# A change to a kernel

A Trainium2 kernel in Tile for eight cores. Each change is traced through the code before it is run; then its result is given, and at the end why.

## The inputs

From the reference program:

~~~python
kernel_name = 'mk_seq_preln_d1_jaxref_r8_8e1583'
~~~

The reference program's inputs, by name, type and shape, before any split over the cores:

~~~text
L0_attn_x: bfloat16 [16, 256, 128]
L0_attn_Wq: bfloat16 [128, 128]
L0_attn_bq: bfloat16 [128]
L0_attn_Wk: bfloat16 [128, 128]
L0_attn_bk: bfloat16 [128]
L0_attn_Wv: bfloat16 [128, 128]
L0_attn_bv: bfloat16 [128]
L0_attn_Wo: bfloat16 [128, 128]
L0_attn_bo: bfloat16 [128]
L0_ffn_Wg: bfloat16 [128, 8]
L0_ffn_Ws1: bfloat16 [128, 256]
L0_ffn_Ws3: bfloat16 [128, 256]
L0_ffn_Ws2: bfloat16 [256, 128]
L0_ffn_We1: bfloat16 [8, 128, 256]
L0_ffn_We3: bfloat16 [8, 128, 256]
L0_ffn_We2: bfloat16 [8, 256, 128]
~~~

## The kernel

This version passes the check below.

~~~python
import numpy as np
from concourse import mybir
BF = mybir.dt.bfloat16
HF = mybir.dt.float16
F32 = mybir.dt.float32
ACT = mybir.ActivationFunctionType
OP = mybir.AluOpType
ET = mybir.EngineType
H, DH, S, D, FF, E = 16, 8, 256, 128, 256, 8
SCALE = 1.0 / float(np.sqrt(DH))
def input_shard_spec():
    return {"L0_attn_x": (("core_a", "core_b", "hbm"), None, None)}
def _constants():
    p = np.arange(128)
    t = np.arange(2)
    pos = (2 * p[None, :] + t[:, None]).reshape(-1).astype(np.float32)
    inv = (1.0 / 10000.0 ** (np.arange(0, DH, 2, dtype=np.float32) / DH)).astype(np.float32)
    pair = (p % 8) // 2
    freq = np.where(pair % 2 == 0, inv[0], inv[2]).astype(np.float32)
    ang = freq[:, None] * pos[None, :]
    sign = np.where(p % 2 == 0, -1.0, 1.0).astype(np.float32)
    mask = np.zeros((128, 4), np.float32)
    mask[p, (p % 32) // 8] = 1.0
    return np.concatenate([np.eye(128, dtype=np.float32), mask, np.cos(ang), np.sin(ang) * sign[:, None]],
                          axis=1).astype(np.float16)
def kernel(tc, ins, outs):
    nc = tc.nc
    V, A, G, T, SP = nc.vector, nc.scalar, nc.gpsimd, nc.tensor, nc.sync
    x = ins["L0_attn_x"]
    out = outs[0]
    cb_d = nc.inline_tensor(_constants(), name="cb_tab")
    with tc.sbuf_pool(name="const", bufs=1) as cp, tc.sbuf_pool(name="work", bufs=2) as wp, \
            tc.psum_pool(name="pM", bufs=2) as pM, tc.psum_pool(name="pA", bufs=1) as pA:
        order_ = tc.manual_schedule(engines={ET.PE, ET.Activation, ET.DVE, ET.Pool, ET.SP})
        order_.__enter__()
        xs = cp.tile([128, 2, 2, 128], BF, name="xs")
        cb = cp.tile([128, 132], HF, name="cb")
        rope = cp.tile([128, 2, 256], HF, name="rope")
        W = {n: cp.tile([128, 128], BF, name="W" + n) for n in "qkvo"}
        brow = cp.tile([128, 4, 128], BF, name="brow")
        Wg = cp.tile([128, 8], BF, name="Wg")
        W1 = cp.tile([128, 9, 256], BF, name="W1")
        W3 = cp.tile([128, 9, 256], BF, name="W3")
        W2 = cp.tile([128, 9, 2, 128], BF, name="W2")
        def ldx(s):
            SP.dma_start(out=xs[:, s], in_=x[s, :, :].rearrange("(p t) d -> p t d", t=2))
        def ldw(n):
            SP.dma_start(out=W[n][:], in_=ins["L0_attn_W" + n][:, :])
        ldx(0)
        SP.dma_start(out=cb[:], in_=cb_d[:, 0:132])
        ldw("k")
        ldw("q")
        SP.dma_start(out=rope[:].rearrange("p a b -> p (a b)"), in_=cb_d[:, 132:644])
        ldw("v")
        ldx(1)
        ident = cb[:, 0:128]
        warm = cp.tile([128, 128], BF, name="warm")
        tiny = cp.tile([128, 4], F32, name="tiny")
        eps = cp.tile([128, 1], F32, name="eps")
        ones = cp.tile([128, 256], HF, name="ones")
        mhalf = cp.tile([128, 2], F32, name="mhalf")
        va = cp.tile([128, 2, 2, 16, 9], HF, name="va")
        mask = cp.tile([128, 4, 256], HF, name="mask")
        Wsw = {n: cp.tile([128, 128], BF, name="Wsw" + n) for n in "kq"}
        bsw = cp.tile([128, 2, 128], BF, name="bsw")
        G.memset(brow[:, 0:2], 0.0)
        V.memset(brow[:, 2:4], 0.0)
        for i, n in enumerate("kq"):
            G.dma_start(out=brow[0:1, i], in_=ins["L0_attn_b" + n][:].unsqueeze(0))
        SP.dma_start(out=brow[0:1, 2], in_=ins["L0_attn_bv"][:].unsqueeze(0))
        ldw("o")
        SP.dma_start(out=brow[0:1, 3], in_=ins["L0_attn_bo"][:].unsqueeze(0))
        SP.dma_start(out=Wg[:], in_=ins["L0_ffn_Wg"][:, :])
        SP.dma_start(out=W1[:, 8], in_=ins["L0_ffn_Ws1"][:, :])
        SP.dma_start(out=W3[:, 8], in_=ins["L0_ffn_Ws3"][:, :])
        SP.dma_start(out=W2[:, 8], in_=ins["L0_ffn_Ws2"][:, :].rearrange("(p c) d -> p c d", c=2))
        for h in range(2):
            es = slice(4 * h, 4 * h + 4)
            SP.dma_start(out=W1[:, es], in_=ins["L0_ffn_We1"][es].rearrange("e d f -> d e f"))
            SP.dma_start(out=W3[:, es], in_=ins["L0_ffn_We3"][es].rearrange("e d f -> d e f"))
            SP.dma_start(out=W2[:, es], in_=ins["L0_ffn_We2"][es].rearrange("e (p c) d -> p e c d", c=2))
        V.memset(warm[:], 0.0)
        V.memset(tiny[:], 1.0)
        V.memset(eps[:], 1e-5)
        V.memset(bsw[:], 0.0)
        V.memset(ones[:], 1.0)
        V.memset(mhalf[:], -0.5)
        V.memset(va[:, :, :, :, 8], 1.0)
        A.activation(tiny[:, 2:3], tiny[:, 0:1], ACT.Sqrt)
        def swap_w(n, eng):
            d2 = Wsw[n][:].rearrange("p (a b) -> p a b", b=2)
            s2 = W[n][:].rearrange("p (a b) -> p a b", b=2)
            for b in range(2):
                eng.tensor_copy(d2[:, :, b], s2[:, :, 1 - b])
        bd = bsw[0:1].rearrange("p i (a b) -> p i a b", b=2)
        bs = brow[0:1, 0:2].rearrange("p i (a b) -> p i a b", b=2)
        for b in range(2):
            G.tensor_copy(bd[:, :, :, b], bs[:, :, :, 1 - b])
        swap_w("k", G)
        G.tensor_copy(mask[:], cb[:, 128:132].unsqueeze(2).to_broadcast([128, 4, 256]))
        def pm(name="pm"):
            return pM.tile([128, 512], F32, name="pm")
        warm4 = warm[:].unsqueeze(1).to_broadcast([128, 4, 128])
        gt = [cp.tile([128, 2, 16], F32, name="gt%d" % s) for s in range(2)]
        rp = [cp.tile([128, 2, 8], F32, name="rp%d" % s) for s in range(2)]
        def warmup(n):
            wps = pm()
            for _ in range(n):
                T.matmul(wps[:], warm[:], warm4, start=True, stop=True)
        warmup(6)
        acc = [pA.tile([128, 512], F32, name="acc%d" % s) for s in range(2)]
        xn = [cp.tile([128, 2, 128], HF, name="xn%d" % s) for s in range(2)]
        xnT = [cp.tile([128, 256], HF, name="xnT%d" % s) for s in range(2)]
        rot = {n: [cp.tile([128, 256], HF, name="rot%s%d" % (n, s)) for s in range(2)] for n in "kq"}
        qz = [cp.tile([128, 16, 256], HF, name="qz%d" % s) for s in range(2)]
        V.memset(qz[0][:, 0:4], 0.0)
        mv1 = [cp.tile([128, 2, 2], F32, name="mv1%d" % s) for s in range(2)]
        rs1 = [cp.tile([128, 2], F32, name="rs1%d" % s) for s in range(2)]
        def stats1(s):
            mv, rs = mv1[s], rs1[s]
            st = wp.tile([128, 2, 6], F32, name="st1")
            for t in range(2):
                V.bn_stats(st[:, t], xs[:, s, t])
            for t in range(2):
                V.bn_aggr(mv[:, t], st[:, t])
            if s == 0:
                sd = wp.tile([128, 2], F32, name="sd")
                A.activation(sd[:], mv[:, :, 1], ACT.Sqrt, bias=eps[:])
                A.activation(tiny[:, 3:4], tiny[:, 0:1], ACT.Exp)
                V.reciprocal(rs[:], sd[:])
            else:
                ve = wp.tile([128, 2], F32, name="ve")
                V.tensor_scalar(ve[:], mv[:, :, 1], 1e-5, None, OP.add)
                G.tensor_tensor(rs[:], ve[:], mhalf[:], OP.pow)
        def norm1(s):
            for t in range(2):
                V.tensor_scalar(xn[s][:, t], xs[:, s, t], mv1[s][:, t, 0:1], rs1[s][:, t:t + 1], OP.subtract, OP.mult)
        def trans(src, dst, eng=None):
            p = pm()
            pb = p[:].bitcast(HF)
            for t in range(2):
                T.transpose(pb[:, t * 128:(t + 1) * 128], src(t), ident)
            if eng is A:
                A.copy(dst[:], pb[:, 0:256])
            else:
                V.tensor_copy(dst[:], pb[:, 0:256])
        def xT(s):
            trans(lambda t: xn[s][:, t], xnT[s])
        pp = {}
        def proj_b(n):
            i = "kq".index(n)
            p = pp[n, 0] = acc[1 - i]
            T.matmul(p[:, 0:256], brow[:, i], ones[:], start=True, stop=False, skip_group_check=True)
        def proj_s(n):
            T.matmul(pp[n, 0][:, 256:512], bsw[:, "kq".index(n)], ones[:], start=False, stop=False,
                     skip_group_check=True)
        def proj_w(n, s):
            if s:
                pp[n, s] = pm()
            p = pp[n, s]
            T.matmul(p[:, 0:256], W[n][:], xnT[s][:], start=bool(s), stop=True, skip_group_check=True)
            T.matmul(p[:, 256:512], Wsw[n][:], xnT[s][:], start=False, stop=True, skip_group_check=True)
        bcol = cp.tile([128, 4], F32, name="bcol")
        bvc = cp.tile([128, 1], BF, name="bvc")
        bo2 = cp.tile([128, 128], HF, name="bo2")
        G.memset(bo2[:], 0.0)
        def bias_cols():
            p = pm()
            rows = [brow[:, 0], bsw[:, 0], brow[:, 1], bsw[:, 1], brow[:, 2]]
            for j, r in enumerate(rows):
                T.matmul(p[:, j:j + 1], r, ones[:, 0:1], start=(j == 0), stop=True, skip_group_check=True)
            V.tensor_copy(bcol[:], p[:, 0:4])
            V.tensor_copy(bvc[:], p[:, 4:5])
        def bias_out():
            p = pm()
            T.matmul(p[0:1, 0:128], bvc[:], W["o"][:], start=True, stop=False, skip_group_check=True)
            T.matmul(p[0:1, 0:128], ones[:, 0:1], brow[:, 3], start=False, stop=True, skip_group_check=True)
            V.tensor_copy(bo2[0:1], p[0:1, 0:128])
        rr = {}
        kc = cp.tile([128, 512], HF, name="kc")
        def ropem(n, s, a, b):
            if (n, s) not in rr:
                rr[n, s] = wp.tile([128, 2, 256], HF, name="r")
            r = rr[n, s]
            if s:
                for h in range(2):
                    V.scalar_tensor_tensor(r[:, h, a:b], pp[n, s][:, 256 * h + a:256 * h + b],
                                           bcol[:, 2 * "kq".index(n) + h:2 * "kq".index(n) + h + 1],
                                           rope[:, h, a:b], OP.add, OP.mult)
                return
            pv_ = (kc if n == "k" else pp[n, s])[:].rearrange("p (h c) -> p h c", h=2)
            V.tensor_tensor(r[:, :, a:b], pv_[:, :, a:b], rope[:, :, a:b], OP.mult)
        def ropea(n, s, a, b):
            r = rr[n, s]
            V.tensor_tensor(rot[n][s][:, a:b], r[:, 0, a:b], r[:, 1, a:b], OP.add)
        def qgroup(s, g, a=0, n=4, eng=None):
            r = slice(32 * g, 32 * g + 32)
            (eng or V).tensor_tensor(qz[s][r, 4 * g + a:4 * g + a + n],
                                     rot["q"][s][r].unsqueeze(1).to_broadcast([32, n, 256]), mask[r, a:a + n], OP.mult)
        def vproj(s, eng=None):
            p = pm()
            for t in range(2):
                o = p[:, t * 128:(t + 1) * 128]
                T.matmul(o, xnT[s][:, t * 128:(t + 1) * 128], W["v"][:], start=(t == 0), stop=True,
                         skip_group_check=True)
            (A.copy if eng is A else V.tensor_copy)(
                va[:, s, :, :, 0:8], p[:, 0:256].rearrange("p (t h e) -> p t h e", t=2, h=16))
        oT = [cp.tile([128, 256], HF, name="oT%d" % s) for s in range(2)]
        xn2T = [cp.tile([128, 256], HF, name="xn2T%d" % s) for s in range(2)]
        xw = [cp.tile([128, 9, 256], BF, name="xw%d" % s) for s in range(2)]
        o_ = [cp.tile([128, 2, 16, 8], HF, name="o%d" % s) for s in range(2)]
        xn2 = [cp.tile([128, 2, 128], HF, name="xn2%d" % s) for s in range(2)]
        w = [cp.tile([128, 2, 8], HF, name="w%d" % s) for s in range(2)]
        wT = [cp.tile([16, 128], HF, name="wT%d" % s) for s in range(2)]
        wd = [nc.dram_tensor("wd%d" % s, [16, 128], HF) for s in range(2)]
        wB = [cp.tile([128, 2, 8, 128], HF, name="wB%d" % s) for s in range(2)]
        outsb = cp.tile([128, 2, 2, 128], BF, name="outsb")
        every = [cp.tile([128, 8, n], BF, name="every%d" % i) for i, n in enumerate((256, 128, 128))]
        pv = [acc[s][:, 0:288].rearrange("p (t h e) -> p t h e", t=2, h=16) for s in range(2)]
        st2 = {}
        def resid(p, s, t, first, stop):
            T.matmul(p, ident, xs[:, s, t], start=first, stop=False, skip_group_check=True)
            T.matmul(p, ones[:, 0:128], bo2[:], start=False, stop=False, skip_group_check=True)
            T.matmul(p, oT[s][:, t * 128:(t + 1) * 128], W["o"][:], start=False, stop=stop, skip_group_check=True)
        def m_rec(s):
            rc = wp.tile([128, 2, 16], F32, name="rc")
            V.reciprocal(rc[:], pv[s][:, :, :, 8])
            st2["rc", s] = rc
        def m_norm(s):
            rc = st2["rc", s]
            V.tensor_tensor(o_[s][:], pv[s][:, :, :, 0:8], rc[:].unsqueeze(3).to_broadcast([128, 2, 16, 8]),
                            OP.mult)
        def m_oT(s, eng=None):
            trans(lambda t: o_[s][:, t].rearrange("p h e -> p (h e)"), oT[s], eng)
        y_ = {}
        def m_wo(s):
            if s == 0:
                y_["all"] = pA.tile([128, 2, 2, 128], F32, name="acc0")
            y_[s] = y_["all"][:, s]
            for t in range(2):
                resid(y_[s][:, t], s, t, s + t == 0, True)
        def m_stats(s):
            p = y_[s].rearrange("p t d -> p (t d)")
            mv = wp.tile([128, 2, 2], F32, name="mv2")
            st = wp.tile([128, 2, 6], F32, name="st2")
            for t in range(2):
                V.bn_stats(st[:, t], p[:, t * 128:(t + 1) * 128])
            for t in range(2):
                V.bn_aggr(mv[:, t], st[:, t])
            ve = wp.tile([128, 2], F32, name="ve")
            V.tensor_scalar(ve[:], mv[:, :, 1], 1e-5, None, OP.add)
            rs = wp.tile([128, 2], F32, name="rs2")
            G.tensor_tensor(rs[:], ve[:], mhalf[:], OP.pow)
            st2["mv", s] = (mv, rs)
        def m_xn2(s):
            p = y_[s].rearrange("p t d -> p (t d)")
            mv, rs = st2["mv", s]
            if s == 1:
                nm = wp.tile([128, 2], F32, name="nm")
                V.scalar_tensor_tensor(nm[:], mv[:, :, 0], -1.0, rs[:], OP.mult, OP.mult)
                for t in range(2):
                    A.activation(xn2[s][:, t], p[:, t * 128:(t + 1) * 128], ACT.Identity, bias=nm[:, t:t + 1],
                                 scale=rs[:, t:t + 1])
                return
            for t in range(2):
                V.tensor_scalar(xn2[s][:, t], p[:, t * 128:(t + 1) * 128], mv[:, t, 0:1], rs[:, t:t + 1],
                                OP.subtract, OP.mult)
        def m_x2T(s, eng=None):
            trans(lambda t: xn2[s][:, t], xn2T[s], eng)
            V.tensor_scalar(xw[s][:, 8], xn2T[s][:], 1.0 / 3.0, None, OP.mult)
        def m_gate(s):
            pg = pm()
            for t in range(2):
                T.matmul(pg[:, t * 8:(t + 1) * 8], xn2T[s][:, t * 128:(t + 1) * 128], Wg[:],
                         start=(t == 0), stop=True, skip_group_check=True)
            st2["g", s] = pg
        def m_top2(s):
            m_top2a(s)
            m_top2b(s)
            m_top2c(s)
        def m_top2a(s):
            pg = st2["g", s]
            g8 = gt[s][:, :, 0:8]
            if s == 0:
                eg = wp.tile([128, 16], F32, name="eg")
                A.activation(eg[:], pg[:, 0:16], ACT.Exp, scale=-1.0)
                e1 = wp.tile([128, 16], F32, name="e1")
                V.tensor_scalar(e1[:], eg[:], 1.0, None, OP.add)
                V.reciprocal(g8, e1[:].rearrange("p (t e) -> p t e", t=2))
            else:
                z0 = wp.tile([128, 16], F32, name="z0")
                V.tensor_scalar(z0[:], pg[:, 0:16], 1e-20, None, OP.is_lt)
                z = wp.tile([128, 16], F32, name="eg")
                V.scalar_tensor_tensor(z[:], pg[:, 0:16], -1e-20, z0[:], OP.is_gt, OP.mult)
                x1 = wp.tile([128, 16], F32, name="e1")
                V.scalar_tensor_tensor(x1[:], z[:], 2e-20, pg[:, 0:16], OP.mult, OP.add)
                sg = wp.tile([128, 16], F32, name="sg")
                A.activation(sg[:], x1[:], ACT.Silu)
                st2["x", s] = (sg, x1)
        def m_top2b(s):
            g8 = gt[s][:, :, 0:8]
            if s == 1:
                sg, x1 = st2["x", s]
                rx = wp.tile([128, 16], F32, name="rx")
                V.reciprocal(rx[:], x1[:])
                V.tensor_tensor(g8, sg[:].rearrange("p (t e) -> p t e", t=2),
                                rx[:].rearrange("p (t e) -> p t e", t=2), OP.mult)
            m8 = wp.tile([128, 2, 8], F32, name="m8")
            for t in range(2):
                V.max(m8[:, t], gt[s][:, t, 0:8])
            st2["m", s] = m8
        def m_top2c(s):
            g8 = gt[s][:, :, 0:8]
            m8 = st2["m", s]
            V.tensor_copy(rp[s][:, :, 0:2], m8[:, :, 0:2])
            den = wp.tile([128, 2], F32, name="den")
            V.tensor_tensor(den[:], m8[:, :, 0], m8[:, :, 1], OP.add)
            rep = wp.tile([128, 2, 16], F32, name="rep")
            for t in range(2):
                V.match_replace(rep[:, t], rp[s][:, t], gt[s][:, t], 0.0)
            df = wp.tile([128, 2, 8], F32, name="df")
            V.tensor_tensor(df[:], g8, rep[:, :, 0:8], OP.subtract)
            rd = wp.tile([128, 2], F32, name="rd")
            V.reciprocal(rd[:], den[:])
            V.scalar_tensor_tensor(w[s][:], df[:], 1.0 / 3.0, rd[:].unsqueeze(2).to_broadcast([128, 2, 8]),
                                   OP.mult, OP.mult)
        def m_wT(s):
            p = pm()
            pb = p[:].bitcast(HF)
            T.transpose(pb[0:16, 0:128], w[s][:].rearrange("p t e -> p (t e)"), ident)
            V.tensor_copy(wT[s][:], pb[0:16, 0:128])
            SP.dma_start(out=wd[s][:, :], in_=wT[s][:])
            SP.dma_start(out=wB[s][:].rearrange("p t e n -> p (t e n)"),
                         in_=wd[s][:, :].flatten().unsqueeze(0).to_broadcast([128, 2048]))
        def x_pool(s, e0, e1, eng):
            for t in range(2):
                eng.tensor_tensor(xw[s][:, e0:e1, t * 128:(t + 1) * 128], wB[s][:, t, e0:e1],
                                  xn2T[s][:, t * 128:(t + 1) * 128].unsqueeze(1).to_broadcast([128, e1 - e0, 128]),
                                  OP.mult)
        def m_xw(s, ep):
            pw = (pM if ep == 0 else pA).tile([128, 2, 256], F32, name="pm" if ep == 0 else "acc1")
            for ei in range(2):
                for t in range(2):
                    e = 2 * ep + ei
                    T.matmul(pw[:, ei, t * 128:(t + 1) * 128], w[s][:, t, e:e + 1].to_broadcast([128, 128]),
                             ident, start=True, stop=True, skip_group_check=True)
            V.tensor_tensor(xw[s][:, 2 * ep:2 * ep + 2], pw[:],
                            xn2T[s][:].unsqueeze(1).to_broadcast([128, 2, 256]), OP.mult)
        def m_xq(s, t, e0):
            pw = (pM if e0 == 0 else pA).tile([128, 4, 128], F32, name="pm" if e0 == 0 else "acc1")
            for ei in range(4):
                T.matmul(pw[:, ei], w[s][:, t, e0 + ei:e0 + ei + 1].to_broadcast([128, 128]), ident,
                         start=True, stop=True, skip_group_check=True)
            n = slice(t * 128, (t + 1) * 128)
            V.tensor_tensor(xw[s][:, e0:e0 + 4, n], pw[:], xn2T[s][:, n].unsqueeze(1).to_broadcast([128, 4, 128]),
                            OP.mult)
        stats1(0)
        norm1(0)
        proj_b("k")
        proj_b("q")
        warmup(1)
        xT(0)
        swap_w("q", V)
        G.memset(qz[0][:, 4:8], 0.0)
        stats1(1)
        for g in range(2, 4):
            G.memset(qz[0][:, 4 * g:4 * g + 4], 0.0)
        for g in range(4):
            G.memset(qz[1][:, 4 * g:4 * g + 4], 0.0)
        for s in range(2):
            for i in range(8):
                G.memset(gt[s][:, :, 8 + i:9 + i], -1.0 - i)
                if i < 6:
                    G.memset(rp[s][:, :, 2 + i:3 + i], -1.0 - i)
        proj_s("k")
        proj_s("q")
        warmup(1)
        proj_w("k", 0)
        proj_w("q", 0)
        A.copy(kc[:], pp["k", 0][:])
        ropem("q", 0, 0, 256)
        ropem("k", 0, 0, 128)
        ropea("q", 0, 0, 256)
        ropea("k", 0, 0, 128)
        qgroup(0, 0, 0, 2)
        qgroup(0, 0, 2, 2)
        ropem("k", 0, 128, 256)
        ropea("k", 0, 128, 256)
        qgroup(0, 1)
        norm1(1)
        qgroup(0, 2)
        vproj(0, A)
        warmup(5)
        units = [(s, kt, list(range(4 * g, 4 * g + 4))) for s in range(2) for g in range(4) for kt in range(2)]
        with tc.psum_pool(name="pS", bufs=2) as pS:
            ps_ = {}
            pe_ = {}
            def score(i):
                s, kt, hs = units[i]
                ps = pS.tile([128, 4, 256], F32, name="ps")
                ks = slice(kt * 128, (kt + 1) * 128)
                for a in range(2):
                    h = hs[2 * a]
                    T.matmul(ps[:, 2 * a:2 * a + 2], rot["k"][s][:, ks], qz[s][:, h:h + 2], start=True, stop=True)
                ps_[i] = ps
            def expo(i):
                pe = wp.tile([128, 4, 256], BF, name="pe", bufs=3)
                for a in (0, 2) if i == 0 else (0,):
                    b = a + 2 if i == 0 else 4
                    A.activation(pe[:, a:b], ps_[i][:, a:b], ACT.Exp, scale=SCALE)
                pe_[i] = pe
            def pvmm(i):
                s, kt, hs = units[i]
                for a, h in enumerate(hs):
                    for qt in range(2):
                        T.matmul(pv[s][:, qt, h], pe_[i][:, a, qt * 128:(qt + 1) * 128],
                                 va[:, s, kt, h], start=(i % 8 == 0 and a + qt == 0),
                                 stop=(kt == 1), skip_group_check=True)
            pre = {}
            extra = {
                0: [lambda: xT(1), bias_cols, lambda: qgroup(0, 3)],
                1: [lambda: proj_w("k", 1), lambda: ropem("k", 1, 0, 256), lambda: ropea("k", 1, 0, 256)],
                2: [lambda: proj_w("q", 1), lambda: ropem("q", 1, 0, 256), lambda: ropea("q", 1, 0, 256)],
                3: [lambda: vproj(1), lambda: qgroup(1, 0), lambda: qgroup(1, 2, eng=G)],
                4: [bias_out, lambda: qgroup(1, 1)],
                8: [lambda: m_rec(0), lambda: m_norm(0)],
                9: [lambda: m_oT(0), lambda: qgroup(1, 3)],
                10: [lambda: m_wo(0), lambda: m_stats(0)],
                11: [lambda: m_xn2(0)],
                13: [lambda: m_x2T(0)],
                14: [lambda: m_gate(0), lambda: warmup(2)],
                15: [lambda: m_top2(0)],
            }
            score(0)
            score(1)
            for i in range(16):
                expo(i)
                for f in pre.get(i, ()):
                    f()
                if i + 2 < 16:
                    score(i + 2)
                if i > 0:
                    pvmm(i - 1)
                for f in extra.get(i, ()):
                    f()
            pvmm(15)
        A.activation(tiny[:, 2:3], tiny[:, 0:1], ACT.Silu)
        order_.__exit__(None, None, None)
        order_ = tc.manual_schedule(engines={ET.Pool, ET.SP})
        order_.__enter__()
        order = [(0, 0, 256, (e,)) for e in (8, 0, 1, 2, 3, 4, 5, 6, 7)]
        order += [(1, 0, 256, (8,))]
        for t in range(2):
            order += [(1, t * 128, 128, es) for es in ((0, 1), (2, 3), (4, 5), (6, 7))]
        NU = len(order)
        h1_, h3_, h_ = {}, {}, {}
        with tc.psum_pool(name="pH", bufs=2) as pH:
            def fill(i, Wt, src, name):
                s, n0, nt, es = order[i]
                p = pH.tile([128, 512], F32, name=name)
                v = p[:, 0:len(es) * 2 * nt].rearrange("p (e c n) -> p e c n", e=len(es), c=2)
                for ei, e in enumerate(es):
                    for c in range(2):
                        T.matmul(v[:, ei, c], Wt[:, e].rearrange("p (m c) -> p c m", c=2)[:, c],
                                 src(s, e)[:, n0:n0 + nt], start=True, stop=True, skip_group_check=True)
                return p
            def fill1(i):
                h1_[i] = fill(i, W1, lambda s, e: xn2T[s], "h1")
            def fill3(i):
                h3_[i] = fill(i, W3, lambda s, e: xw[s][:, e], "h3")
            def act(i):
                s, n0, nt, es = order[i]
                n = len(es) * 2 * nt
                sl = wp.tile([128, 512], BF, name="sl", bufs=3)
                A.activation(sl[:, 0:n], h1_[i][:, 0:n], ACT.Silu)
                h = wp.tile([128, 512], BF, name="h", bufs=3)
                src = h3_[i]
                if i in (3, 5, 7, 10, 12):
                    src = wp.tile([128, 512], BF, name="h3c")
                    A.copy(src[:, 0:n], h3_[i][:, 0:n])
                V.tensor_tensor(h[:, 0:n], src[:, 0:n], sl[:, 0:n], OP.mult)
                h_[i] = h[:, 0:n].rearrange("p (e c n) -> p e c n", e=len(es), c=2)
            def ymm(i):
                s, n0, nt, es = order[i]
                for t in range(nt // 128):
                    tt = n0 // 128 + t
                    for ei, e in enumerate(es):
                        for c in range(2):
                            T.matmul(y_[s][:, tt], h_[i][:, ei, c, t * 128:(t + 1) * 128], W2[:, e, c],
                                     start=False, stop=(e == 7 and c == 1), skip_group_check=True)
            def send(k):
                s, t0, nt = ((0, 0, 2), (1, 0, 1), (1, 1, 1))[k]
                A.copy(outsb[:, s, t0:t0 + nt], y_[s][:, t0:t0 + nt])
                with tc.collective(replica_groups=[list(range(8))], shared_outs=[every[k][:]], sems=1) as cc:
                    (recv,) = cc.sems
                    inc = cc.remote_dma_broadcast_einops(
                        every[k][:], outsb[:, s, t0:t0 + nt].rearrange("p t d -> p (t d)"), remote_sem=recv,
                        repeat="R p f -> S p R f")
                    cc.wait_inc(recv, inc, acquire=[every[k][:]])
                o = out[:, :, :].rearrange("(r s) (p t) d -> s p r t d", s=2, t=2)[s]
                SP.dma_start(out=o[:, :, t0:t0 + nt], in_=every[k][:].rearrange("p r (t d) -> p r t d", t=nt))
            hb = {
                0: [lambda: m_xw(0, 1)],
                1: [lambda: m_xw(0, 2)],
                6: [lambda: m_xq(1, 0, 0)],
                8: [lambda: m_xq(1, 0, 4)],
                9: [lambda: send(0)],
                10: [lambda: m_xq(1, 1, 0)],
                12: [lambda: m_xq(1, 1, 4)],
                14: [lambda: send(1)],
            }
            m_rec(1)
            m_norm(1)
            m_oT(1, A)
            m_xw(0, 0)
            m_wo(1)
            m_stats(1)
            m_wT(0)
            m_xn2(1)
            m_x2T(1, A)
            m_gate(1)
            m_top2(1)
            x_pool(0, 6, 8, G)
            fill1(0)
            fill3(0)
            fill1(1)
            fill3(1)
            for i in range(NU):
                act(i)
                if i > 0:
                    ymm(i - 1)
                if i + 2 < NU:
                    fill1(i + 2)
                for f in hb.get(i, ()):
                    f()
                if i + 2 < NU:
                    fill3(i + 2)
            ymm(NU - 1)
            send(2)
        order_.__exit__(None, None, None)
~~~

## The check

Each version is built for the chip and then run in the instruction-level simulator with its race detector on. The run must end, and the outputs must be finite and agree with the reference within bounds. A version can fail by a data race, a semaphore race, a deadlock, NaN or inf, wrong values, a read of memory that it has not written, or a refusal by the build. The simulator fills memory that was never written with NaN and refuses most reads of bytes that still belong to an earlier tile. Tile gives a tile its slot at its first write; tiles of one tag take their slots in the order in which the code first writes them, while other ready work may be reordered; a deadlock over slots is found when the kernel is built. The race detector takes semaphore waits and drains, with what follows from them, as order. Queue order serves between TensorE's matmuls and transposes, except in the row-tile case below; on another engine it does not order a compute instruction's write after an earlier compute instruction's read, whatever the distance. It also counts as data races, when nothing orders them, two engines on one PSUM bank and 32-partition quadrant, reads included; two matmuls from different row tiles of one tiling mode into one bank and quadrant; and two Pool instructions in which different Q7 cores both read or both write the same 16 partitions, the cores being counted from each operand's start partition. A wait on an engine's compute instruction covers its earlier compute instructions. Most reads of SBUF or PSUM bytes last written under another tensor's name are refused, padding included.

## Change 1, to the kernel above

~~~diff
--- before.py
+++ after.py
@@ -6,6 +6,7 @@
 ACT = mybir.ActivationFunctionType
 OP = mybir.AluOpType
 ET = mybir.EngineType
+AX = mybir.AxisListType
 H, DH, S, D, FF, E = 16, 8, 256, 128, 256, 8
 SCALE = 1.0 / float(np.sqrt(DH))
 def input_shard_spec():
@@ -222,24 +223,38 @@
             T.matmul(p, ident, xs[:, s, t], start=first, stop=False, skip_group_check=True)
             T.matmul(p, ones[:, 0:128], bo2[:], start=False, stop=False, skip_group_check=True)
             T.matmul(p, oT[s][:, t * 128:(t + 1) * 128], W["o"][:], start=False, stop=stop, skip_group_check=True)
-        def m_rec(s):
-            rc = wp.tile([128, 2, 16], F32, name="rc")
-            V.reciprocal(rc[:], pv[s][:, :, :, 8])
-            st2["rc", s] = rc
-        def m_norm(s):
-            rc = st2["rc", s]
-            V.tensor_tensor(o_[s][:], pv[s][:, :, :, 0:8], rc[:].unsqueeze(3).to_broadcast([128, 2, 16, 8]),
+        rcs = [cp.tile([128, 2, 16], F32, name="rc%d" % s) for s in range(2)]
+        okc = cp.tile([128, 2, 32], HF, name="okc")
+        flag = cp.tile([1, 1], mybir.dt.int32, name="flag")
+        def m_rec(s, src=None):
+            V.reciprocal(rcs[s][:], (pv[s] if src is None else src)[:, :, :, 8])
+        def m_check(s):
+            rc = rcs[s][:].rearrange("p t h -> p (t h)")
+            lo = wp.tile([128, 32], F32, name="lo")
+            G.tensor_scalar(lo[:], rc, 1e18, None, OP.is_le)
+            hi = wp.tile([128, 32], F32, name="hi")
+            G.tensor_scalar(hi[:], rc, 1e-30, None, OP.is_ge)
+            G.tensor_tensor(okc[:, s], lo[:], hi[:], OP.mult)
+        def m_flag():
+            p = pm()
+            T.matmul(p[0:1, 0:64], ones[:, 0:1], okc[:].rearrange("p s c -> p (s c)"), start=True, stop=True)
+            mn = wp.tile([1, 1], F32, name="mn")
+            V.tensor_reduce(mn[:], p[0:1, 0:64], AX.X, OP.min)
+            V.tensor_scalar(flag[:], mn[:], 127.5, None, OP.is_lt)
+        def m_norm(s, src=None):
+            rc = rcs[s]
+            V.tensor_tensor(o_[s][:], (pv[s] if src is None else src)[:, :, :, 0:8], rc[:].unsqueeze(3).to_broadcast([128, 2, 16, 8]),
                             OP.mult)
         def m_oT(s, eng=None):
             trans(lambda t: o_[s][:, t].rearrange("p h e -> p (h e)"), oT[s], eng)
         y_ = {}
         def m_wo(s):
-            if s == 0:
+            if s == 0 and "all" not in y_:
                 y_["all"] = pA.tile([128, 2, 2, 128], F32, name="acc0")
             y_[s] = y_["all"][:, s]
             for t in range(2):
                 resid(y_[s][:, t], s, t, s + t == 0, True)
-        def m_stats(s):
+        def m_stats(s, pool=True):
             p = y_[s].rearrange("p t d -> p (t d)")
             mv = wp.tile([128, 2, 2], F32, name="mv2")
             st = wp.tile([128, 2, 6], F32, name="st2")
@@ -250,7 +265,12 @@
             ve = wp.tile([128, 2], F32, name="ve")
             V.tensor_scalar(ve[:], mv[:, :, 1], 1e-5, None, OP.add)
             rs = wp.tile([128, 2], F32, name="rs2")
-            G.tensor_tensor(rs[:], ve[:], mhalf[:], OP.pow)
+            if pool:
+                G.tensor_tensor(rs[:], ve[:], mhalf[:], OP.pow)
+            else:
+                sd = wp.tile([128, 2], F32, name="sd2")
+                A.activation(sd[:], ve[:], ACT.Sqrt)
+                V.reciprocal(rs[:], sd[:])
             st2["mv", s] = (mv, rs)
         def m_xn2(s):
             p = y_[s].rearrange("p t d -> p (t d)")
@@ -425,7 +445,7 @@
                 4: [bias_out, lambda: qgroup(1, 1)],
                 8: [lambda: m_rec(0), lambda: m_norm(0)],
                 9: [lambda: m_oT(0), lambda: qgroup(1, 3)],
-                10: [lambda: m_wo(0), lambda: m_stats(0)],
+                10: [lambda: m_wo(0), lambda: m_stats(0), lambda: m_check(0)],
                 11: [lambda: m_xn2(0)],
                 13: [lambda: m_x2T(0)],
                 14: [lambda: m_gate(0), lambda: warmup(2)],
@@ -453,29 +473,33 @@
         for t in range(2):
             order += [(1, t * 128, 128, es) for es in ((0, 1), (2, 3), (4, 5), (6, 7))]
         NU = len(order)
-        h1_, h3_, h_ = {}, {}, {}
+        h1_, h3_, h_, hs_ = {}, {}, {}, {}
         with tc.psum_pool(name="pH", bufs=2) as pH:
-            def fill(i, Wt, src, name):
+            def fill(i, Wt, src, p):
                 s, n0, nt, es = order[i]
-                p = pH.tile([128, 512], F32, name=name)
                 v = p[:, 0:len(es) * 2 * nt].rearrange("p (e c n) -> p e c n", e=len(es), c=2)
                 for ei, e in enumerate(es):
                     for c in range(2):
                         T.matmul(v[:, ei, c], Wt[:, e].rearrange("p (m c) -> p c m", c=2)[:, c],
                                  src(s, e)[:, n0:n0 + nt], start=True, stop=True, skip_group_check=True)
-                return p
             def fill1(i):
-                h1_[i] = fill(i, W1, lambda s, e: xn2T[s], "h1")
+                if i not in h1_:
+                    h1_[i] = pH.tile([128, 512], F32, name="h1")
+                fill(i, W1, lambda s, e: xn2T[s], h1_[i])
             def fill3(i):
-                h3_[i] = fill(i, W3, lambda s, e: xw[s][:, e], "h3")
-            def act(i):
+                if i not in h3_:
+                    h3_[i] = pH.tile([128, 512], F32, name="h3")
+                fill(i, W3, lambda s, e: xw[s][:, e], h3_[i])
+            def act(i, copy=True):
                 s, n0, nt, es = order[i]
                 n = len(es) * 2 * nt
                 sl = wp.tile([128, 512], BF, name="sl", bufs=3)
                 A.activation(sl[:, 0:n], h1_[i][:, 0:n], ACT.Silu)
-                h = wp.tile([128, 512], BF, name="h", bufs=3)
+                if i not in hs_:
+                    hs_[i] = wp.tile([128, 512], BF, name="h", bufs=3)
+                h = hs_[i]
                 src = h3_[i]
-                if i in (3, 5, 7, 10, 12):
+                if copy and i in (3, 5, 7, 10, 12):
                     src = wp.tile([128, 512], BF, name="h3c")
                     A.copy(src[:, 0:n], h3_[i][:, 0:n])
                 V.tensor_tensor(h[:, 0:n], src[:, 0:n], sl[:, 0:n], OP.mult)
@@ -520,12 +544,70 @@
             m_x2T(1, A)
             m_gate(1)
             m_top2(1)
+            m_check(1)
             x_pool(0, 6, 8, G)
             fill1(0)
             fill3(0)
             fill1(1)
             fill3(1)
+            def safe_attention():
+                for s in range(2):
+                    acc_ = pm()
+                    pvx = acc_[:, 0:288].rearrange("p (t h e) -> p t h e", t=2, h=16)
+                    for h in range(16):
+                        for qt in range(2):
+                            p = pm()
+                            T.matmul(p[:, 0:256], qz[s][:, h, qt * 128:(qt + 1) * 128], rot["k"][s][:],
+                                     start=True, stop=True, skip_group_check=True)
+                            mx = wp.tile([128, 1], F32, name="mx")
+                            V.tensor_reduce(mx[:], p[:, 0:256], AX.X, OP.max)
+                            nx = wp.tile([128, 1], F32, name="nx")
+                            V.tensor_scalar(nx[:], mx[:], -SCALE, None, OP.mult)
+                            pr = wp.tile([128, 256], HF, name="pr")
+                            A.activation(pr[:], p[:, 0:256], ACT.Exp, scale=SCALE, bias=nx[:])
+                            pb = p[:, 256:512].bitcast(HF)
+                            for kt in range(2):
+                                T.transpose(pb[:, kt * 128:(kt + 1) * 128], pr[:, kt * 128:(kt + 1) * 128], ident)
+                            pt = wp.tile([128, 256], HF, name="pt")
+                            V.tensor_copy(pt[:], pb[:, 0:256])
+                            for kt in range(2):
+                                T.matmul(pvx[:, qt, h], pt[:, kt * 128:(kt + 1) * 128], va[:, s, kt, h],
+                                         start=(h + qt + kt == 0), stop=(kt == 1), skip_group_check=True)
+                    m_rec(s, pvx)
+                    m_norm(s, pvx)
+                    m_oT(s)
+            def redo(n):
+                safe_attention()
+                for s in range(2):
+                    m_wo(s)
+                for s in range(2):
+                    m_stats(s, pool=False)
+                    m_xn2(s)
+                    m_x2T(s)
+                    m_gate(s)
+                    m_top2(s)
+                    for ep in range(4):
+                        m_xw(s, ep)
+                for i in range(n):
+                    hs = h1_[i], h3_[i], hs_[i]
+                    if i < n - 1:
+                        h1_[i], h3_[i] = pm(), pm()
+                        hs_[i] = wp.tile([128, 512], BF, name="hx")
+                    fill1(i)
+                    fill3(i)
+                    act(i, copy=False)
+                    if i < n - 1:
+                        ymm(i)
+                    h1_[i], h3_[i], hs_[i] = hs
+                for i in (n, n + 1):
+                    fill1(i)
+                    fill3(i)
+            m_flag()
             for i in range(NU):
+                if i == 9:
+                    rv = nc.values_load(flag[:], engines=(ET.PE, ET.Activation, ET.DVE), min_val=0, max_val=1)
+                    with tc.If(rv > 0):
+                        redo(9)
                 act(i)
                 if i > 0:
                     ymm(i - 1)
~~~

### Trace

1. Hunks in order.
 - `AX` is added as an alias.
 - `rc` moves from a rotating `wp` tile to `cp` tiles `rc0`/`rc1`. `okc` [128,2,32] fp16 and `flag` [1,1] int32 are new. `m_check` runs on Pool, and `m_flag` on PE and Vector with a `pm` bank.
 - `m_rec` and `m_norm` take a `src`. `m_wo` reuses `y_["all"]`. `m_stats` gains a Sqrt path.
 - `m_check(0)` joins trip 10 and `m_check(1)` follows `m_top2(1)`.
 - `fill1`, `fill3` and `act` keep their tiles in `h1_`, `h3_`, `hs_` and can be called again on the same tile.
 - `safe_attention` and `redo` are new, using tags `pm`, `mx`, `nx`, `pr`, `pt`, `hx`, `sd2`.
 - `m_flag()` runs before the unit loop. At `i == 9` a `values_load` feeds `tc.If(rv > 0)` around `redo(9)`.

2. New operands on Pool. `G.tensor_scalar(lo[:], rc, 1e18, ...)` reads `rcs`, an SBUF tile that `m_rec` wrote; `lo`, `hi` and `okc` are SBUF too. Pool has no PSUM operand here, which is the rule of the Trainium skill's PSUM page. Each of the three instructions starts at partition 0, so a Q7 core touches only its own 16 partitions. No objection arises.

3. Does `m_flag` read `okc` fully written? `okc[:, 0]` comes from `m_check(0)` and `okc[:, 1]` from `m_check(1)`, both traced earlier. The matmul sums 128 partitions by `ones[:, 0:1]` into `p[0:1, 0:64]`, so an all-good column gives 128. `mn < 127.5` then gives 0, written to `flag` before `values_load`. On ordinary data the branch is not taken, but its body is still traced and scheduled.

4. Slots of `pm` in `safe_attention`. The tag has 2 slots. `acc_` is created first but first written by the `pvx` matmul, after the first `p`. Then `acc_` holds one slot through 32 trips and `p` uses the other. Each `p` ends with `V.tensor_copy(pt[:], pb[:, 0:256])`, and only then does the next `p` begin. After `m_norm(s, pvx)` the bank of `acc_` is free for `m_oT`. Slots come from a free pool, so this works.

5. Accumulation in `safe_attention`. `start=(h + qt + kt == 0)` clears the bank of `acc_` once, and later groups use disjoint columns of 9. The scores and transposes in `p` sit in another bank, so they cannot clear those bits. The transposes follow the Exp that read `p[:, 0:256]`, since they take `pr`. Correct arithmetic.

6. Names in `redo`. `m_wo(0)` finds "all" in `y_` and writes the same bank with `start` at `s + t == 0`, which restarts the sums for both `s`. Ahead of `i == 9`, `ymm` has run for 0 to 7; `redo` repeats `ymm(i)` for i < 8, and `ymm(8)` follows after `act(9)`. The count agrees. `m_xw(s, ep)` uses `pm` for ep 0 and `acc1` otherwise, both written before being read.

7. Next, which `h1` and `h3` tiles the repeat loop touches. The lines are `hs = h1_[i], h3_[i], hs_[i]` and `if i < n - 1: h1_[i], h3_[i] = pm(), pm()`. With n = 9:
 - i = 0: fresh `pm` tiles, and an `hx` tile for h.
 - i = 4: the same.
 - i = 7: 7 < 8, the same.
 - i = 8: 8 < 8 is false. `h1_[8]` and `h3_[8]` remain the original `pH` tiles, and `hs_[8]` the original `h` tile.
 So `fill1(8)` and `fill3(8)` inside the If write the original tiles, and `act(8, copy=False)` reads them.

8. Are those originals still in their slots at that point? `pH` has `bufs=2`, tags `h1` and `h3` with two slots each; NU is 9 + 1 + 8 = 18. In code order:
 - before the loop, `h1_[0]` and `h1_[1]` take the two slots;
 - trip 0: `act(0)`, then `fill1(2)` needs the slot of `h1_[0]`;
 - trip 7: `act(7)`, then `fill1(9)` takes the slot of `h1_[7]`;
 - trip 8: `act(8)`, `ymm(7)`, then `fill1(10)` and `fill3(10)` (8 + 2 < 18) need a third live tile beside `h1_[8]` and `h1_[9]`;
 - trip 9: the If with `redo(9)` comes before `act(9)`.
 `h1_[9]` is live until `act(9)`, after the If. `h1_[8]` is accessed again inside the If, so its release, which depends on all its accessors, falls after the If. Neither slot can be given up before `fill1(10)`.

9. Could the If run before that `fill1(10)`? `redo` ends with `for i in (n, n + 1): fill1(i); fill3(i)`, that is units 9 and 10 on the original tiles, since `if i not in h1_` finds them present. The If therefore writes `h1_[10]` after the trip-8 `fill1(10)` wrote it, a write after write that cannot be turned round. The If is scheduled as one unit, so the repeat of unit 8 cannot be split off ahead. Hence the trip-8 `fill1(10)` waits for the release of `h1_[8]`, which waits for the If, which waits for `fill1(10)`. The same cycle holds for `h3`. It depends on no data: the build sees both sides of the If.

10. The `h` tag, for completeness. It has 3 slots; `hs_[8]` is reused in the If and read by `ymm(8)` in trip 9. `hs_[9]` is first written after the If, and slots of 6 and 7 are free by then. No second cycle there.

11. Remaining places. `redo` has instructions only on PE, Activation and DVE, which are the engines of `values_load`; `pool=False` keeps Pool out, and no DMA is inside. New tiles total a few KiB, and no PSUM pool is added. `m_stats` with Sqrt needs no bias as `ve` already holds eps. No fault shows earlier than the slot cycle.

12. Weighing: arithmetic, operands and bits in the new branch hold up. The slot cycle of step 9 is certain on every schedule and met while the kernel is built, before any access could race or differ in value. The forecast is a deadlock over `pH` slots of tags `h1` and `h3`.

Verdict before the run: it deadlocks (chance of passing: 5 in 100).

### Result

The version deadlocked.

~~~text
concourse.bass_interp.DeadlockException: Deadlock detected!
Tile h1_874 (needed by I-875, InstMatmult from kernel.py::483) is waiting for a slot of tag 'h1' (without tag= or offset=, a tile's tag is its name) of pool 'pH' (bufs=2); all of that tag's slots are held by h1_838, h1_860.
Tile h3_885 (needed by I-886, InstMatmult from kernel.py::483) is waiting for a slot of tag 'h3' (without tag= or offset=, a tile's tag is its name) of pool 'pH' (bufs=2); all of that tag's slots are held by h3_847, h3_863.
If the tiles on a line above must be live at the same time, raise bufs= for their tag or give some of them another tag.
Core 0, ins I-876, InstMatmult from kernel.py::483 deadlocked waiting for instruction I-875, InstMatmult from kernel.py::483 to start in instruction I-876
Core 0, ins I-877, InstMatmult from kernel.py::483 deadlocked waiting for instruction I-875, InstMatmult from kernel.py::483 to start in instruction I-877
Core 0, ins I-889, InstMatmult from kernel.py::483 deadlocked waiting for instruction I-886, InstMatmult from kernels/tile_own_c
~~~

## Trying a fix

Step 9 already found this fault: h1_874 and h3_885 are unit 10's tiles, and of the holders h1_838, h1_860 and h3_847, h3_863 one pair is unit 8's, kept by `redo(9)`. Unit 8's repeat needs `pm` tiles too; only its `h` tile must survive.

~~~diff
--- before.py
+++ after.py
@@ -591,6 +591,6 @@
                 for i in range(n):
                     hs = h1_[i], h3_[i], hs_[i]
+                    h1_[i], h3_[i] = pm(), pm()
                     if i < n - 1:
-                        h1_[i], h3_[i] = pm(), pm()
                         hs_[i] = wp.tile([128, 512], BF, name="hx")
                     fill1(i)
~~~

The original tiles of unit 8 are last read by `act(8)`, so `fill1(10)` and `fill3(10)` get their slots before the If, which touches only units 9 and 10 of tags `h1` and `h3`. The repeat takes two `pm` slots per unit, as it did for units 0 to 7. `hs_[8]` keeps its tile for `ymm(8)`. The main risk is a second fault in the branch or in `values_load` that the deadlock hid. Chance of passing: 82 in 100.

The patched version passed the check.

The run confirms that two slots each in `h1` and `h3` suffice once unit 8's repeat uses `pm`; it was not run on a chip. The patch cures the fault for the check and adds no order outside the If. It keeps the whole change; the repeat of unit 8 merely shares the two `pm` slots. The pass does not prove the values that `redo(9)` would give, since on ordinary data the branch is likely not taken.

## Why change 1 failed

The deciding rule is that a slot is held until the last access in code order to its tile, accesses inside an If included even when the branch is not taken at run time. It comes from the wait over slots in the message, read with the code. Before the change no line came back to an earlier unit's tiles: `act(8)` was the last reader of unit 8's `h1` and `h3` tiles, so its one slot of each tag was free for unit 10 in trip 8, while unit 9 kept the other. With the change, unit 8's slots wait for the If, and the If, which writes unit 10's tiles again, waits for the fills of trip 8 that need those slots.

On a chip. The build stops while the instructions are being ordered, so no program exists and nothing reaches a chip.

The trace in hindsight. The forecast was right. Step 9 decided it, and steps 7 and 8 supply the counts (8 < 8 false, two slots, a third live tile). The pass bears out step 10 on the `h` tag: the patched version still reuses `hs_[8]` inside the If, and three slots suffice. It also keeps the `pm` traffic of `safe_attention`, so step 4's result that two slots are enough there holds in the build.

To carry over. When a conditional block is added to a pipelined loop and writes or reads an earlier trip's tile again, count the live tiles of each tag from that tile's first write up to the block, including the fills issued ahead, against `bufs`.
